# A change to a kernel

A Trainium2 kernel in raw Bass. Each change is traced through the code before it is run; then its result is given, and at the end why.

## The inputs

From the reference program:

~~~python
kernel_name = 'mk_vit_tower_cls_d2_tok_img1024_r4_761f64'
~~~

The reference program's inputs, by name, type and shape:

~~~text
x: float32 [16, 3, 96, 96]
cls_tok: float32 [1, 1, 256]
L0_tok_Wp: float32 [768, 256]
L0_tok_bp: float32 [256]
L0_tok_ln1_g: float32 [768]
L0_tok_ln1_b: float32 [768]
L0_tok_ln2_g: float32 [256]
L0_tok_ln2_b: float32 [256]
L0_attn_Wq: float32 [256, 256]
L0_attn_bq: float32 [256]
L0_attn_Wk: float32 [256, 256]
L0_attn_bk: float32 [256]
L0_attn_Wv: float32 [256, 256]
L0_attn_bv: float32 [256]
L0_attn_Wo: float32 [256, 256]
L0_attn_bo: float32 [256]
L0_ffn_centroids: float32 [8, 256]
L0_ffn_ln_g: float32 [8, 256]
L0_ffn_ln_b: float32 [8, 256]
L0_ffn_w1: float32 [8, 1024, 256]
L0_ffn_b1: float32 [8, 1024]
L0_ffn_w2: float32 [8, 256, 1024]
L0_ffn_b2: float32 [8, 256]
L1_attn_w_q: float32 [256, 256]
L1_attn_w_k: float32 [256, 256]
L1_attn_w_v: float32 [256, 256]
L1_attn_w_o: float32 [256, 256]
L1_ffn_router_w: float32 [256, 8]
L1_ffn_router_b: float32 [8]
L1_ffn_w1: float32 [8, 256, 2048]
L1_ffn_w2: float32 [8, 1024, 256]
~~~

## The kernel

This version passes the check below. Parts that the changes do not touch are left out, as marked.

~~~python
from contextlib import ExitStack
import numpy as np
import concourse.bass as bass
from concourse import mybir
P = 128
IMAGES, CHANNELS, SIDE, PATCH = 16, 3, 96, 16
GRID = SIDE // PATCH
SEQ = GRID * GRID + 1
TOKENS = IMAGES * SEQ
TILES = -(-TOKENS // P)
ROWS = TILES * P
D = 256
DC = D // P
PD = PATCH * PATCH * CHANNELS
PC = PD // P
HEADS, HD = 16, 16
PAIRS = IMAGES // 2
PW = 2 * SEQ
# ... lines 19 to 33 left out
SCALE = HD ** -0.5
# ... lines 35 to 43 left out
def constant_columns():
    p = np.arange(P)[:, None]
    token = np.arange(ROWS).reshape(TILES, P).T
    inv_freq = 1.0 / 10000.0 ** (np.arange(0, HD, 2, dtype=np.float32) / HD)
    angle = np.outer(np.arange(SEQ, dtype=np.float32), inv_freq.astype(np.float32))
    freq = (np.arange(P) % HD) // 2
    sign = np.where(np.arange(P) % 2 == 0, -1.0, 1.0)[:, None]
    q = np.arange(P) % QPAD
    causal = np.where(np.arange(SEQ)[None, :] > q[:, None], NEG, 0.0)
    valid = (token < TOKENS)
    image = np.where(valid, token // SEQ, -1)
    is_patch = valid & (token % SEQ != 0)
    flat = np.arange(ROWS)
    own_block = np.append(np.arange(EXPERTS - 1), LAST_BLOCK)
    tables = {
        "ident": np.eye(P),
        "minus_half": np.full((P, TILES), -0.5),
        "cos": np.cos(angle).T[freq],
# ... lines 62 to 67 stand in the diff
        "pad_slot": np.where(valid, 0, DUMP + token - TOKENS),
        "earlier": np.triu(np.ones((P, P)), 1),
        "ones": np.ones((P, P)),
        "first": (valid[:, :, None] * (EXPERTS - np.arange(EXPERTS))).reshape(P, -1),
        "full": np.broadcast_to(WIN * np.arange(1, 1 + SPILLS), (P, SPILLS)),
        "own_window": np.broadcast_to(WIN * own_block - 1, (P, EXPERTS)),
        "to_spill": np.broadcast_to(WIN * (STATIC - own_block), (P, EXPERTS)),
        "last_slot": WIN * LAST_BLOCK + p,
        "upto": np.broadcast_to(np.tril(np.ones((EXPERTS, EXPERTS))).reshape(-1), (P, EXPERTS * EXPERTS)),
# ... lines 77 to 84 stand in the diff
    for name, table in tables.items():
        where[name] = (at, at + table.shape[1])
        at += table.shape[1]
    join = lambda ts: np.concatenate([np.asarray(t, np.float32) for t in ts.values()], 1)
    return join(tables), join(row_tables), where
CONST, CONST_ROWS, CONST_AT = constant_columns()
CONST_FIRST = P + TILES
def vit_tower(nc, xp, cls_ln2b, Wp, ln1, bp, ln2_g, const, const_rows, wa0, ba0, wo0, bo0, cent, w1_0, w2_0, par_0, b2_0,
              wa1, router, router_b, w1_1, w2_1, out):
    with ExitStack() as ctx:
        def sb(name, shape, dt=F32):
            return ctx.enter_context(nc.sbuf_tensor(name, shape, dt))
        def sem(name):
            return ctx.enter_context(nc.semaphore(name))
        slots_in = nc.dram_tensor("slots_in", [SLOTS, D], F32)
        slots_out = nc.dram_tensor("slots_out", [SLOTS, D], F32)
        slot_row = nc.dram_tensor("slot_row", [P, TILES], F32)
        cst = sb("cst", [P, CONST.shape[1]])
        def table(name, rows=P):
# ... lines 104 to 110 stand in the diff
        earlier_b = sb("earlier_b", [P, P], BF16)
        ones_b = sb("ones_b", [P, P], BF16)
        arena = sb("arena", [P, RING0 * SLOT0])
        late = arena[:, EARLY0 * SLOT0:]
        patches = late[:, 0:TILES * PD].rearrange("p (t d) -> p t d", d=PD)
        wide = late[:, TILES * PD:TILES * PD + IMAGES * D]
        rest = late[:, TILES * PD + IMAGES * D:]
        patchT = wide[:, 0:PC * ROWS].rearrange("p (c n) -> p c n", n=ROWS)
        vD = wide[0:PW].rearrange("p (i d) -> p i d", d=D)
        wp_s = sb("wp_s", [P, PC, D])
# ... lines 121 to 138 left out
        vT = xd_z[:].rearrange("p a t d -> p (a t d)")[:, 0:DC * IMAGES * 2 * SEQ].rearrange(
            "p (c i o k) -> p c i o k", c=DC, i=IMAGES, o=2)
        xT = sb("xT", [P, DC, ROWS])
        oT = sb("oT", [P, DC, ROWS])
        xqb = sb("xqb", [P, TILES, D], BF16)
        xTb = sb("xTb", [P, DC, ROWS], BF16)
# ... lines 145 to 162 left out
        invT = sb("invT", [P, ROWS])
        wsum = sb("wsum", [P, 4])
        wmean = sb("wmean", [P, 4])
        wscale = sb("wscale", [P, 4])
        qk_scale = sb("qk_scale", [P, 1])
        qr, kr = (patches[:].rearrange("p t d -> p (t d)")[:, i * DC * ROWS:(i + 1) * DC * ROWS].rearrange("p (c n) -> p c n", n=ROWS)
                  for i in range(2))
        qW = sb("qW", [P, 2, DC, 2, QPAD])
        pT = rest[0:PW, 0:2 * 8 * P].rearrange("p (b g n) -> p b g n", b=2, g=8)
        vM = rest[0:PW, 2 * 8 * P:2 * 8 * P + 4 * D].rearrange("p (b j d) -> p b j d", b=2, j=2)
        kM = rest[:, 2 * 8 * P + 4 * D:2 * 8 * P + 4 * D + 16 * DC * SEQ].rearrange("p (b c j a k) -> p b c j a k", b=2, c=DC, j=2, a=4)
        sc = sb("sc", [P, 2, 2, 8 * SEQ])
# ... lines 175 to 181 stand in the diff
        gate = sb("gate", [P, TILES])
        r1 = sb("r1", [P, TILES, EXPERTS + 1])
        rsmall = sb("rsmall", [P, TILES])
        hot = sb("hot", [P, TILES + 1, EXPERTS], BF16)
        rank = sb("rank", [P, TILES, EXPERTS])
        cmp = sb("cmp", [P, 2 * TILES * IMAGES])
        nwin = sb("nwin", [P, EXPERTS])
        wend = sb("wend", [P, EXPERTS])
        wbeg = sb("wbeg", [P, EXPERTS])
        winexp = sb("winexp", [P, SPILLS + 3])
# ... lines 192 to 210 left out
        slot_of_token = sc[:].rearrange("p b r n -> p (b r n)")[:, 0:ROWS]
        psum = ctx.enter_context(nc.psum_tensor("psum", [P, 8, 512], F32))
        block = None
        S = {}
        def s(name):
            if name not in S:
                S[name] = sem(name)
            return S[name]
# ... lines 219 to 240 left out
        def loads(sp):
# ... lines 242 to 248 left out
            for dst, src in ((bp_s, bp), (ln2g_s, ln2_g)):
                sp.dma_start(dst[:], src.rearrange("(a d) -> a d", a=1).to_broadcast([P, D])).then_inc(s("in_rows"), 16)
            sp.dma_start(cls_s[:], cls_ln2b[:]).then_inc(s("in_rows"), 16)
            sp.dma_start(cst[:, CONST_FIRST:], const[:, CONST_FIRST:]).then_inc(s("in_const"), 16)
            sp.dma_start(cst_rows[:], const_rows[:]).then_inc(s("in_const"), 16)
# ... lines 254 to 289 left out
        def rows_vector(layer):
            kind, dst = (1, xd) if layer == 0 else (0, x)
            for i in range(ON_SCALAR, TILES):
                nc.vector.tensor_scalar(dst[:, i, :], h[:, i, :], mv[:, i, 0:1], rstd_both[:, kind, i:i + 1],
                                        ALU.subtract, ALU.mult).then_inc(s("rows_normed"), 1)
        def rows_scalar(act, layer):
            kind, dst = (1, xd) if layer == 0 else (0, x)
            act.wait_ge(s("shift_ready"), 1 + 2 * layer)
            for i in range(ON_SCALAR):
                nc.scalar.activation(dst[:, i, :], h[:, i, :], ACT.Identity, bias=shift_both[:, kind, i:i + 1],
# ... lines 300 to 306 left out
        def embed_vector(dve, do):
            nc.vector.memset(zero[:], 0.0).then_inc(s("zeros"), 1)
            do(nc.vector.memset(oT[:], 0.0))
# ... lines 310 to 328 left out
            for stage, i in EMBED_STAGES:
# ... lines 330 to 348 left out
                elif stage == "h":
# ... lines 350 to 352 left out
                    do(nc.vector.tensor_tensor(rstd_of("y", i), rstd_of("y", i), table("is_patch")[:, i:i + 1], ALU.mult))
# ... lines 354 to 370 left out
        def embed_gpsimd(pool):
            pool.wait_ge(s("in_first"), 16)
            for n, (kind, i) in enumerate(EMBED_POWERS):
                k = POWERS_OF[kind]
                pool.wait_ge(s("veps_ready"), n + 1)
                nc.gpsimd.tensor_tensor(rstd3[:, k, i:i + 1], veps3[:, k, i:i + 1], table("minus_half")[:, 0:1],
                                        ALU.pow).then_inc(s("rstd_ready"), 1)
        def two_banks(c):
            b = 2 * (c % 2)
            return psum[:, b:b + 2, :].rearrange("p b n -> p (b n)")[:, 0:ROWS]
# ... lines 381 to 385 left out
        def embed_scalar(act, do):
            act.wait_ge(s("in_embed"), 32)
            for c in range(PC):
                nc.scalar.activation(wpg_s[:, c, :], wp_s[:, c, :], ACT.Copy, scale=ln1_s[:, 0, c:c + 1]).then_inc(s("wpg_ready"), 1)
            for i in range(TILES):
                act.wait_ge(s("patchT_ps"), i + 1)
                nc.scalar.activation(patchT[:, :, i * P:(i + 1) * P], patch_banks(i).rearrange("p (c n) -> p c n", n=P),
                                     ACT.Copy).then_inc(s("patchT"), 1)
                if i == 0:
                    act.wait_ge(s("in_first"), 16)
                    nc.scalar.activation(identb[:], ident, ACT.Copy)
            act.wait_ge(s("in_const"), 32)
            nc.scalar.activation(earlier_b[:], table("earlier"), ACT.Copy)
            nc.scalar.activation(ones_b[:], table("ones"), ACT.Copy)
            nc.scalar.activation(causal_b[:], table("causal"), ACT.Copy).then_inc(s("identb_ready"), 1)
# ... lines 401 to 403 left out
        def turn_embedded_tensor(pe, i):
            pe.wait_ge(s("x_normed"), i + 1)
            for c in range(DC):
                last = nc.tensor.transpose(bank(turned_bank(i))[:, c * P:(c + 1) * P], x[:, i, c * P:(c + 1) * P], ident)
            last.then_inc(s("turned_ps"), 1)
        def turn_embedded_scalar(act, i):
            act.wait_ge(s("turned_ps"), i + 1)
            nc.scalar.activation(xT[:, :, i * P:(i + 1) * P], bank(turned_bank(i))[:, 0:DC * P].rearrange("p (c n) -> p c n", n=P),
                                 ACT.Copy).then_inc(s("turned"), 1)
        def embed_tensor(pe):
# ... lines 414 to 430 left out
            def row_constants(i):
                if i >= 2:
                    pe.wait_ge(s("h_made"), i - 1)
                nc.tensor.matmul(psum[:, 6 + i % 2, 0:D], patch_row[:, i * P:(i + 1) * P], cls_s[:],
# ... lines 435 to 469 left out
        def turn_scalar(act, dst, turned):
            for i in range(TILES):
                act.wait_ge(s("turned_ps"), turned * TILES + i + 1)
                nc.scalar.activation(dst[:, :, i * P:(i + 1) * P], psum[:, i, 0:DC * P].rearrange("p (c n) -> p c n", n=P),
                                     ACT.Copy).then_inc(s("turned"), 1)
        swapped = patches[:].rearrange("p t d -> p (t d)")[:, 2 * DC * ROWS:2 * DC * ROWS + 4 * HALF].rearrange("p (s n) -> p s n", n=HALF)
        def bank(b, parts=P):
            return psum[0:parts, b, :]
        def keep_warm(pe, b, count):
            for _ in range(count):
                nc.tensor.matmul(bank(b)[:, 0:8 * SEQ], identb[:], causal_b[:], start=True, stop=True)
        def attention(layer):
            done = layer * PAIRS
            read = layer * (PAIRS + 2) + 2
# ... lines 484 to 491 left out
            by_key = [("t", p) for p in range(PAIRS)]
# ... lines 493 to 504 left out
            def project_tensor(pe, first=0, end=len(units)):
                for n in range(first, end):
# ... lines 507 to 521 left out
                    if unit[0] == "t":
                        p = unit[1]
                        pe.wait_ge(s("v_read" + L), DC * (p // (PAIRS // 2) + 1))
                        for j in range(2):
                            for c in range(DC):
                                last = nc.tensor.transpose(
                                    unit_psum(n, PW)[:, j * D + c * P:j * D + (c + 1) * P],
# ... lines 529 to 535 left out
            def values_twice(c, half):
                return vT[:, c, half * IMAGES // 2:(half + 1) * IMAGES // 2, :, :]
            def twice(tokens):
                return tokens.rearrange("p (i o k) -> p i o k", o=1, k=SEQ).to_broadcast([P, IMAGES // 2, 2, SEQ])
# ... lines 540 to 550 left out
            def rotate_vector(dve, half):
                images = lambda a: a.rearrange("p (i k) -> p i k", k=SEQ)
                over_images = lambda name: table(name).rearrange("p (o k) -> p o k", o=1).to_broadcast([P, IMAGES // 2, SEQ])
# ... lines 554 to 578 left out
            def project_scalar(act):
                for n, unit in enumerate(units):
# ... lines 581 to 591 left out
                        nc.scalar.activation(rotated_part(turns.index(unit)), unit_psum(n)[:, 0:HALF], ACT.Identity,
                                             bias=ba0_s[:, g, c:c + 1]).then_inc(s("qk_read" + L), 1)
                    if unit[0] == "t":
                        p = unit[1]
                        act.wait_ge(s("unit" + L), n + 1)
                        nc.scalar.activation(vD[:, 2 * p:2 * p + 2, :], unit_psum(n, PW).rearrange("p (j d) -> p j d", d=D),
                                             ACT.Copy).then_inc(s("t_read" + L), 1)
            def scores_psum(buf):
                return psum[:, 2 * buf:2 * buf + 2, 0:8 * SEQ]
            def scores_tensor(pe, p, buf):
# ... lines 602 to 608 stand in the diff
                        rows = slice(64 * j, 64 * j + QPAD)
                        for r in range(2):
                            if layer == 0:
                                block = slice(64 * r, 64 * r + QPAD)
                                nc.tensor.matmul(bank(2 * buf + r)[rows, columns], identb[block, block], causal_b[block, columns],
                                                 start=True, stop=False)
                            last = nc.tensor.matmul(bank(2 * buf + r)[rows, columns], qW[64 * r:64 * r + 64, buf, c, j, :],
                                                    kM[64 * r:64 * r + 64, buf, c, j, :, :].rearrange("p a k -> p (a k)"),
                                                    start=(layer == 1), stop=True)
                last.then_inc(s("sc_ps"), 1)
            def early(p):
                return isinstance(p, int) and p < 2
            def turn_probs_tensor(pe, p, buf):
                pe.wait_ge(s("exp"), done + p + 1)
                if not (isinstance(p, int) and p == 0):
                    pe.wait_ge(s("pT_ready"), done + p)
                for g in range(8):
                    last = nc.tensor.transpose(bank(4 + g // 4, PW)[:, (g % 4) * P:(g % 4 + 1) * P],
                                               prob[:, buf, 2 * g:2 * g + 2, :].rearrange("p a k -> p (a k)"), ident)
                last.then_inc(s("pT_ps"), 1)
            def output_tensor(pe, p, buf):
                pe.wait_ge(s("pT_ready"), done + p + 1)
                pe.wait_ge(s("vM_ready"), done + p + 1)
                dst = bank(6 + buf)
                for g in range(8):
                    r, c, hp = g // 4, (g // 2) % 2, g % 2
                    row = 64 * r + 32 * hp
                    for j in range(2):
# ... lines 637 to 646 stand in the diff
                    project_tensor(pe, 0, LATE + 2)
                    pe.wait_ge(s("t_read" + L), PAIRS)
                    scores_tensor(pe, 0, 0)
                    project_tensor(pe, LATE + 2)
                    scores_tensor(pe, 1, 1)
                else:
                    project_tensor(pe)
                for kind in ("qk", "t", "v"):
                    pe.wait_ge(s(f"{kind}_read" + L), read_count(len(units), kind))
                if layer == 1:
                    keep_warm(pe, 6, 8)
                    scores_tensor(pe, 0, 0)
# ... lines 659 to 670 stand in the diff
                        pe.wait_ge(s("pT_ready"), done + PAIRS)
                    for c in range(DC):
                        if layer == 0:
                            last = nc.tensor.matmul(tile_bank(i), oT[:, c, i * P:(i + 1) * P], wo0_s[:, c, :], start=(c == 0), stop=(c == DC - 1))
                        else:
                            last = nc.tensor.transpose(tile_bank(i)[:, c * P:(c + 1) * P], oT[:, c, i * P:(i + 1) * P], ident)
                    last.then_inc(s("finished" + L), 1)
# ... lines 678 to 685 stand in the diff
                finish(3)
                keep_warm(pe, 5, 4)
                finish(4)
            def softmax_vector(dve, p, buf):
                heads = lambda a: a.rearrange("p r (n k) -> p r n k", k=SEQ)
                dve.wait_ge(s("sc_ps"), done + p + 1)
                nc.vector.reduce_max(smax[:, buf], heads(scores_psum(buf)), AX.X).then_inc(s("smax"), 1)
                dve.wait_ge(s("smax"), done + p + 1)
                if not early(p):
                    dve.wait_ge(s("exp"), done + p - 1)
# ... lines 696 to 714 stand in the diff
                    residual_bias_vector(dve, do)
                else:
# ... lines 717 to 731 stand in the diff
                if not early(p):
                    pool.wait_ge(s("sc_ps"), done + p - 1)
                pair = lambda a: a[:, :, bass.ds(p * PW, PW)].rearrange("p c (j k) -> p c j k", k=SEQ)
                nc.gpsimd.tensor_copy(qW[:, buf, :, :, 0:SEQ], pair(qr))
                for c in range(DC):
                    last = nc.gpsimd.tensor_tensor(
                        kM[:, buf, c, :, :, :],
                        kr[:, c, bass.ds(p * PW, PW)].rearrange("p (j o k) -> p j o k", o=1, k=SEQ).to_broadcast([P, 2, 4, SEQ]),
                        table("head4").rearrange("p (o a u) -> p o a u", o=1, u=1).to_broadcast([P, 2, 4, SEQ]), ALU.mult)
                last.then_inc(s("kM_ready"), 1)
            def gpsimd(pool):
# ... lines 743 to 747 left out
                if layer == 0:
                    add_gpsimd(pool, 1)
                pool.wait_ge(s("rotated") if layer == 0 else s("qk_read" + L), len(turns))
                with pool.Fori(2, PAIRS // 2) as u:
                    for b in range(2):
                        spread_gpsimd(pool, u * 2 + b, b)
            def mask_values_scalar(act, p, buf):
                act.wait_ge(s("o_read"), read + p - 1)
                of_heads = lambda a, odd: a.rearrange("p j (n a d) -> p (j n) a d", a=2, d=HD)[:, :, odd, :]
                for odd in range(2):
# ... lines 758 to 763 stand in the diff
                    if not early(p):
# ... lines 765 to 777 stand in the diff
                act.wait_ge(s("t_read" + L), PAIRS)
                step(0, 0)
                step(1, 1)
                with act.Fori(1, PAIRS // 2 - 1) as u:
                    for b in range(2):
# ... lines 783 to 788 stand in the diff
        def moe(layer):
            L = f"_m{layer}"
            F1 = FF * (1 + layer)
            w1, w2 = (w1_0, w2_0) if layer == 0 else (w1_1, w2_1)
            logit_w = cent_s if layer == 0 else router_s
            HC = F1 // P
            SLOT, EARLY, RING = (SLOT0, EARLY0, RING0) if layer == 0 else (SLOT1, EARLY1, RING1)
            LOOPED, EXTRA, LAST = STATIC % RING, EXPERTS % RING, (EXPERTS - 1) % RING
            def w1_slot(slot):
                return arena[:, slot * SLOT:slot * SLOT + DC * F1]
# ... lines 799 to 808 left out
            def tail_windows(engine, body):
                engine.wait_ge(s("table"), 1 + layer)
                count, pairs = load_count(engine), load_pairs(engine)
                with engine.Fori(0, pairs) as u:
# ... lines 813 to 816 left out
            def logits_tensor(pe):
                def logits(i):
                    pe.wait_ge(s("turned"), (1 + layer) * TILES + i + 1)
                    for c in range(DC):
                        last = nc.tensor.matmul(bank(7)[:, i * EXPERTS:(i + 1) * EXPERTS], xT[:, c, i * P:(i + 1) * P],
# ... lines 822 to 829 left out
                keep_warm(pe, 6, 8)
                pe.wait_ge(s("hot"), 1 + layer)
                ranks = bank(5)[:, 0:(TILES + 1) * EXPERTS]
# ... lines 833 to 837 left out
                keep_warm(pe, 4, 4)
            def route_vector(dve, do):
# ... lines 840 to 845 left out
                logits = bank(7)[:, 0:TILES * EXPERTS].rearrange("p (t e) -> p t e", e=EXPERTS)
# ... lines 847 to 857 left out
                do(nc.vector.tensor_tensor(mark, mark, table("first").rearrange("p (t e) -> p t e", e=EXPERTS), ALU.mult))
# ... lines 859 to 869 left out
                ranks = bank(5)[:, 0:TILES * EXPERTS].rearrange("p (t e) -> p t e", e=EXPERTS)
                do(nc.vector.scalar_tensor_tensor(out=rank[:], in0=ranks, scalar=1.0, in1=picked, op0=ALU.add, op1=ALU.mult))
                for b in range(2):
                    for i in range(TILES):
                        nc.vector.tensor_scalar(chosen[:, i, b * WIN:(b + 1) * WIN], table("slot"), rank[:, i, b:b + 1], None,
                                                ALU.is_equal).then_inc(s("chosen"), 1)
                counts = bank(5)[:, TILES * EXPERTS:(TILES + 1) * EXPERTS]
                c5 = cmp[:, 0:EXPERTS * SPILLS].rearrange("p (e t) -> p e t", t=SPILLS)
                placed = do.post(nc.vector.tensor_tensor(mark, rank[:], per_expert(table("own_window")), ALU.add))
                do(nc.vector.tensor_tensor(c5, counts.rearrange("p (e o) -> p e o", o=1).to_broadcast([P, EXPERTS, SPILLS]),
                                           table("full").rearrange("p (o t) -> p o t", o=1).to_broadcast([P, EXPERTS, SPILLS]), ALU.is_gt))
                do(nc.vector.reduce_sum(nwin[:], c5, AX.X))
                c8 = cmp[:, EXPERTS * SPILLS:EXPERTS * (SPILLS + EXPERTS)].rearrange("p (e f) -> p e f", f=EXPERTS)
                do(nc.vector.tensor_tensor(c8, table("upto").rearrange("p (e f) -> p e f", f=EXPERTS),
# ... lines 884 to 886 left out
                do(nc.vector.scalar_tensor_tensor(out=wbeg[:], in0=wbeg[:], scalar=float(WIN), in1=table("to_spill"), op0=ALU.mult, op1=ALU.add))
# ... lines 888 to 893 left out
                do(nc.vector.tensor_tensor(slot_f[:], slot_f[:], table("pad_slot"), ALU.add))
                nc.vector.tensor_copy(slot_i[:], slot_f[:]).then_inc(s("slots"), 1)
            def tables_vector(dve, do):
                cw = cmp[:, 0:(SPILLS + 2) * EXPERTS].rearrange("p (w e) -> p w e", e=EXPERTS)
                do(nc.vector.tensor_tensor(cw, wend[:].rearrange("p (o e) -> p o e", o=1).to_broadcast([P, SPILLS + 2, EXPERTS]),
                                           table("window").rearrange("p (w o) -> p w o", o=1).to_broadcast([P, SPILLS + 2, EXPERTS]), ALU.is_le))
# ... lines 900 to 912 left out
                dve.sem_inc(s("table"), 1)
# ... lines 914 to 919 left out
                do(nc.vector.reciprocal(gate[:], gate[:]))
# ... lines 921 to 932 left out
            def dispatch_gpsimd(pool):
# ... lines 934 to 937 left out
                for i in range(TILES):
                    pool.indirect_dma_start(out=slots_in[:, :], out_offset=bass.IndirectOffsetOnAxis(ap=slot_i[:, i:i + 1], axis=0),
                                            in_=rows[:, i, :], in_offset=None).then_inc(s("dispatched" + L), 16)
                def store(w, u, b):
                    pool.wait_ge(s("z_ready" + L), w + 1)
                    pool.dma_start(slots_out[bass.ds(w * WIN, WIN), :], zw[:, b, :]).then_inc(s(f"z_stored{b}" + L), 16)
# ... lines 944 to 949 left out
                nc.gpsimd.tensor_tensor(stored[:], table("ones")[0:1, 0:1], table("ones")[0:1, 0:1], ALU.mult).then_inc(s("all_stored"), 1)
                pool.wait_ge(s("all_stored"), layer + 1)
                for i in range(TILES):
                    pool.indirect_dma_start(out=z[:, i, :], out_offset=None, in_=slots_out[:, :],
                                            in_offset=bass.IndirectOffsetOnAxis(ap=slot_gi[:, i:i + 1], axis=0)).then_inc(s(f"z_back{i}"), 16)
            def load_weights(sp, e, slot):
                for dst, src in ((w1_slot(slot), w1), (w2_slot(slot), w2)):
                    sp.dma_start(dst, src[bass.ds(e, 1), :, :].rearrange("e p n -> (e p) n")).then_inc(s(f"w_in{slot}" + L), 16)
# ... lines 958 to 964 left out
            def load_b2(sp, e, b):
                if layer == 0:
                    sp.dma_start(b2_s[:, b, :], b2_0[bass.ds(e, 1), :].to_broadcast([P, D])).then_inc(s(f"b2_in{b}"), 16)
            def weights_sync(sp):
                sp.wait_ge(s("o_ps"), (1 + layer) * PAIRS)
# ... lines 970 to 976 left out
                sp.dma_start(slot_of_token, slot_row.rearrange("p t -> (p t)").rearrange("(a n) -> a n", a=1).to_broadcast([P, ROWS])).then_inc(s("row_in"), 16)
# ... lines 978 to 989 left out
                def load(w, u, b, slot, spilt):
                    e = sp.value_load(winexp_i[0:1, bass.ds(spilt, 1)], min_val=0, max_val=EXPERTS - 1)
                    sp.wait_ge(s("xw_used" + L), u * 2 + EXPERTS)
                    sp.dma_start(xw[:, b, :], slots_in[bass.ds(w * WIN, WIN), :]).then_inc(s(f"xw_in{b}" + L), 16)
                    if layer == 0:
                        sp.wait_ge(s("hid_ready" + L), (w - 1) * FC)
                        sp.dma_start(par_s[:, EXPERTS if b == 1 else STATIC, :], par_0[bass.ds(e, 1), :, :].rearrange("e p n -> (e p) n")).then_inc(s(f"par_in{b}"), 16)
# ... lines 997 to 1001 left out
                sp.wait_ge(s("table"), 1 + layer)
                count, pairs = load_count(sp), load_pairs(sp)
                with sp.Fori(0, pairs) as u:
# ... lines 1005 to 1010 left out
            def turned_rows(b):
                return bank(7 * b)[:, 0:DC * P]
            def expert_tensor(pe):
# ... lines 1014 to 1026 left out
                def hidden(rows, slot, hids):
                    w1v = w1_slot(slot).rearrange("p (k f) -> p k f", f=F1)
                    for f in range(FC):
# ... lines 1030 to 1033 left out
                        for part in range(1 + layer):
                            for k in range(DC):
                                last = nc.tensor.matmul(bank(1 + f % 4)[:, part * WIN:(part + 1) * WIN],
# ... lines 1037 to 1039 left out
                def output(into, slot, hids):
                    w2v = w2_slot(slot).rearrange("p (f n) -> p f n", n=D)
                    for f in range(FC):
                        pe.wait_ge(s("hid_ready" + L), hids + f + 1)
                        last = nc.tensor.matmul(bank(into)[:, 0:D], hid[:, f, :], w2v[:, f, :], start=(f == 0), stop=(f == FC - 1))
# ... lines 1045 to 1080 left out
                for i in range(TILES):
                    nc.tensor.matmul(bank(1 + i)[:, 0:D], in_last[:, i * P:(i + 1) * P], zw_last[:], start=True, stop=True).then_inc(s("y_moe"), 1)
            def expert_vector(dve, do):
                def rows_out(b, turned_count, hids, gains, dst=None):
# ... lines 1085 to 1088 left out
                    dst = xwT[:, b] if dst is None else dst
                    if layer == 0:
                        for c in range(DC):
                            last = nc.vector.tensor_scalar(dst[:, c, :], turned[:, c, :], par_s[:, gains, c:c + 1],
                                                           par_s[:, gains, DC + c:DC + c + 1], ALU.mult, ALU.add)
                    else:
                        last = nc.vector.tensor_copy(dst, turned)
                    last.then_inc(s("xwT_ready" + L), 1)
                def gated(b, acts):
                    for f in range(FC):
                        dve.wait_ge(s("act_ready" + L), acts + f + 1)
                        nc.vector.tensor_tensor(hid[:, f, :], bank(1 + f % 4)[:, WIN:2 * WIN], act_a[:, f % 2, :],
                                                ALU.mult).then_inc(s("hid_ready" + L), 1)
                def rows_back(b, done, stored_count, b2_count):
                    dve.wait_ge(s("win_done" + L), done)
                    if stored_count is not None:
                        dve.wait_ge(s(f"z_stored{b}" + L), stored_count)
                    if layer == 0:
                        dve.wait_ge(s(f"b2_in{b}"), b2_count)
                        nc.vector.tensor_tensor(zw[:, b, :], bank(5 + b)[:, 0:D], b2_s[:, b, :], ALU.add).then_inc(s("z_ready" + L), 1)
                    else:
                        nc.vector.tensor_copy(zw[:, b, :], bank(5 + b)[:, 0:D]).then_inc(s("z_ready" + L), 1)
# ... lines 1111 to 1113 left out
                for e in range(STATIC):
# ... lines 1115 to 1129 left out
                    if e == 2:
                        dve.wait_ge(s("row_in"), 16 + 16 * layer)
                        nc.vector.tensor_scalar(in_last[:].rearrange("k (t p) -> k t p", p=P), slot_of_token.rearrange("k (p t) -> k t p", t=TILES), table("last_slot"), None, ALU.is_equal).then_inc(s("in_last"), 1)
# ... lines 1133 to 1149 left out
                if layer == 0:
                    dve.wait_ge(s("in_moe0"), 48)
                    nc.vector.tensor_tensor(zw_last[:], bank(0)[:, 0:D], b2_last, ALU.add).then_inc(s("z_last"), 1)
                else:
                    nc.vector.tensor_copy(zw_last[:], bank(0)[:, 0:D]).then_inc(s("z_last"), 1)
                    do.until(add_gathered(TILES - 1))
                return add_gathered
            def expert_scalar(act):
                def window(acts, done, gains):
                    for f in range(FC):
                        act.wait_ge(s("hid_ps" + L), acts + f + 1)
                        src = bank(1 + f % 4)[:, 0:WIN]
                        if layer == 0:
                            if f == 0 and done is not None:
                                act.wait_ge(s("win_done" + L), done)
                            last = nc.scalar.activation(hid[:, f, :], src, ACT.Relu, bias=par_s[:, gains, 2 * DC + f:2 * DC + f + 1])
                            last.then_inc(s("hid_ready" + L), 1)
                        else:
                            if done is not None:
# ... lines 1169 to 1190 left out
        def weight_means_vector(dve):
            dve.wait_ge(s("wsum_ps"), 1)
            nc.vector.tensor_scalar(wbar[:], bank(5)[:, 484:500].rearrange("p (a e) -> p a e", e=EXPERTS), -1.0 / D, None,
                                    ALU.mult).then_inc(s("wbar_ready"), 1)
            nc.vector.tensor_scalar(wmean[:], bank(5)[:, 500:504], 1.0 / (D * D), 1e-5, ALU.mult, ALU.max).then_inc(s("wmean_ready"), 1)
        def weight_scales_vector(dve, do):
            dve.wait_ge(s("wmean_ready"), 1)
            do(nc.vector.reciprocal(wscale[:], wmean[:]))
# ... lines 1199 to 1202 left out
            do(nc.vector.tensor_tensor(qk_scale[:], wmean[:, 0:1], wmean[:, 1:2], ALU.mult))
            do(nc.vector.tensor_scalar(qk_scale[:], qk_scale[:], SCALE, None, ALU.mult))
        def quant_weights_vector(dve, do, part):
# ... lines 1206 to 1213 left out
            if part == 2:
                dve.sem_inc(s("wq1_ready"), 1)
        def quant_weights_tensor(pe):
# ... lines 1217 to 1220 left out
            for a, columns in enumerate((cent_s, router_s)):
                for c in range(DC):
                    nc.tensor.matmul(bank(5)[:, 484 + a * EXPERTS:484 + (a + 1) * EXPERTS], table("ones"), columns[:, c, :],
                                     start=(c == 0), stop=(c == DC - 1))
            nc.tensor.matmul(bank(5)[:, 500:504], table("ones"), wsum[:], start=True, stop=True).then_inc(s("wsum_ps"), 1)
        def image_sums(kinds):
            return bank(7)[:, 0:kinds * IMAGES].rearrange("p (a m) -> p a m", m=IMAGES)
        def of_tokens_vector(dve, do, tag, kinds, into):
            dve.wait_ge(s("img_ps" + tag), 1)
            picked = cmp[:, 0:TILES * kinds * IMAGES].rearrange("p (t a m) -> p t a m", a=kinds, m=IMAGES)
            own = table("of_image").rearrange("p (t m) -> p t m", m=IMAGES)
            for a in range(kinds):
                last = do.post(nc.vector.tensor_tensor(picked[:, :, a, :], own, image_sums(kinds)[:, a:a + 1, :].to_broadcast([P, TILES, IMAGES]),
# ... lines 1234 to 1236 left out
        def gains_vector(dve, do, top, scale):
            do(nc.vector.tensor_tensor(amax[:], high[:], scale, ALU.mult))
            do(nc.vector.tensor_scalar(amax[:], amax[:], 1e-5, None, ALU.max))
            inverted = do.post(nc.vector.reciprocal(act_s[:], amax[:]))
# ... lines 1241 to 1260 left out
        def quant_rows_vector(dve, do, add):
# ... lines 1262 to 1274 left out
            do(nc.vector.reciprocal(stat2[:, :, 0], veps[:]))
            nc.vector.tensor_tensor(stat2[:, :, 1], stat2[:, :, 0], mv[:, :, 1], ALU.mult).then_inc(s("stat_x1"), 1)
            for i in range(TILES):
                dve.wait_ge(s("centred_rows"), i + 1)
                extremes = do.post(nc.vector.tensor_reduce(high[:, i:i + 1], x[:, i, :], AX.X, ALU.max, apply_absolute_value=True))
                if i == 1:
                    of_tokens_vector(dve, do, "_x1", 1, tokstat[:, :, 0:1])
                    nc.vector.tensor_scalar(veps_both[:, 1], tokstat[:, :, 0], 1.0 / SEQ, EPS, ALU.mult, ALU.add).then_inc(s("veps_ready"), 1)
# ... lines 1283 to 1288 left out
        def quant_out_vector(dve, do):
# ... lines 1290 to 1298 left out
            for i in range(TILES):
                do.post(nc.vector.tensor_reduce(high[:, i:i + 1], tile_bank(i), AX.X, ALU.max))
                if i == 2:
                    of_tokens_vector(dve, do, "_o1", 2, tokstat[:])
                    do(nc.vector.tensor_scalar(tokstat[:], tokstat[:], 1.0 / SEQ, None, ALU.mult))
# ... lines 1304 to 1319 left out
        def quant_tensor(pe, tag):
            if tag == "_x1":
                pe.wait_ge(s("z_back3"), 16)
            keep_warm(pe, 6, WARM_MATMULS)
            pe.wait_ge(s("stat" + tag), 1)
            statistics = [stat2[:, :, 1]] if tag == "_x1" else [mv[:, :, 0], stat2[:, :, 1]]
            for a, values in enumerate(statistics):
                for i in range(TILES):
                    last = nc.tensor.matmul(image_sums(2)[:, a, :], values[:, i:i + 1].to_broadcast([P, P]),
                                            table("of_image")[:, i * IMAGES:(i + 1) * IMAGES], start=(i == 0), stop=(i == TILES - 1))
            last.then_inc(s("img_ps" + tag), 1)
            keep_warm(pe, 6, WARM_MATMULS)
# ... lines 1332 to 1336 left out
            for i in range(TILES):
# ... lines 1338 to 1343 left out
                if tag == "_x1":
                    keep_warm(pe, 4, 1)
# ... lines 1346 to 1351 left out
        def quant_scalar(act, tag):
            def scaled(i):
                if tag == "_x1":
                    made = nc.scalar.activation(z[:, i, :], x[:, i, :], ACT.Copy, scale=act_s[:, i:i + 1])
# ... lines 1356 to 1358 left out
            def channel_major(i):
                act.wait_ge(s("xqT_ps" + tag), i + 1)
                nc.scalar.activation(xTb[:, :, i * P:(i + 1) * P], turned_bf16(i).rearrange("p (c n) -> p c n", n=P),
                                     ACT.Copy).then_inc(s("xqT" + tag), 1)
            act.wait_ge(s("gain" + tag), 1)
            scaled(1)
            if tag == "_x1":
                nc.scalar.activation(spread[:], inv_s[:].rearrange("p (t o) -> p t o", o=1).to_broadcast([P, TILES, P]),
                                     ACT.Copy).then_inc(s("spread"), 1)
            scaled(3)
            for i in range(TILES):
                channel_major(i)
                if i == 0 and tag == "_x1":
                    act.wait_ge(s("invT_ps"), 1)
                    nc.scalar.activation(invT[:], two_banks(0), ACT.Copy).then_inc(s("invT_ready"), 1)
# ... lines 1374 to 1389 left out
        def _(pool):
            powers = [NORMS]
            def power(kind=0):
                pool.wait_ge(s("veps_ready"), powers[0] + 1)
                nc.gpsimd.tensor_tensor(rstd_both[:, kind], veps_both[:, kind], table("minus_half"), ALU.pow).then_inc(s("rstd_ready"), 1)
# ... lines 1395 to 1445 left out
        def _(dve):
# ... lines 1447 to 1456 left out
            def add_expert(i):
                do.until(add_gathered(i))
                dve.wait_ge(s("y_moe"), i + 1)
                return nc.vector.scalar_tensor_tensor(out=h[:, i, :], in0=bank(1 + i)[:, 0:D], scalar=gate[:, i:i + 1], in1=h[:, i, :],
# ... lines 1461 to 1465 left out
            do(nc.vector.tensor_scalar(rsmall[:], inv_s[:], wmean[:, 3:4], None, ALU.mult))
# ... lines 1467 to 1473 left out
            for i in range(TILES):
                dve.wait_ge(s("y_moe"), TILES + i + 1)
                nc.vector.scalar_tensor_tensor(out=h[:, i, :], in0=bank(1 + i)[:, 0:D], scalar=gate[:, i:i + 1], in1=h[:, i, :],
                                               op0=ALU.mult, op1=ALU.add).then_inc(s("out_ready"), 1)
def kernel(**inputs):
# ... lines 1479 to 1481 left out
    def rows(w):
        return w.reshape(w.shape[0] // P, P, *w.shape[1:]).swapaxes(0, 1)
    def col(v):
        return v.reshape(-1, P).T
    patches = a["x"].reshape(IMAGES, CHANNELS, GRID, PATCH, GRID, PATCH).transpose(0, 2, 4, 3, 5, 1).reshape(IMAGES, SEQ - 1, PD)
    xp = np.zeros((ROWS, PD), np.float32)
    xp[:TOKENS].reshape(IMAGES, SEQ, PD)[:, 1:] = patches
    wq, wk, wv = a["L0_attn_Wq"], a["L0_attn_Wk"], a["L0_attn_Wv"]
    bq, bk, bv = a["L0_attn_bq"], a["L0_attn_bk"], a["L0_attn_bv"]
    e1 = a["L0_ffn_w1"].transpose(0, 2, 1).reshape(EXPERTS, DC, P, FF).transpose(0, 2, 1, 3)
    e2 = a["L0_ffn_w2"].transpose(0, 2, 1).reshape(EXPERTS, FC, P, D).transpose(0, 2, 1, 3)
    f1 = a["L1_ffn_w1"].reshape(EXPERTS, DC, P, 2 * FF).transpose(0, 2, 1, 3)
    f2 = a["L1_ffn_w2"].reshape(EXPERTS, FC, P, D).transpose(0, 2, 1, 3)
    by_expert = lambda v: v.reshape(EXPERTS, -1, P).transpose(0, 2, 1)
    arrays = {
        "xp": rows(xp),
        "cls_ln2b": np.stack([a["cls_tok"].reshape(D), a["L0_tok_ln2_b"]]),
# ... lines 1499 to 1509 left out
        "w1_0": e1.reshape(EXPERTS, P, DC * FF),
        "w2_0": e2.reshape(EXPERTS, P, FC * D),
# ... lines 1512 to 1516 left out
        "w1_1": f1.reshape(EXPERTS, P, DC * 2 * FF),
        "w2_1": f2.reshape(EXPERTS, P, FC * D),
# ... lines 1519 to 1528 left out
    return got.results[0]["out"].reshape(IMAGES, SEQ, D)
~~~

## The check

Each version is built for the chip and then run in the instruction-level simulator with its race detector on. The run must end, and the outputs must be finite and agree with the reference within bounds. A version can fail by a data race, a semaphore race, a deadlock, NaN or inf, wrong values, a read of memory that it has not written, or a refusal by the build. The simulator fills memory that was never written with NaN and refuses most reads of bytes that still belong to an earlier tile.

## Change 1, to the kernel above

~~~diff
--- before.py
+++ after.py
@@ -62,6 +62,7 @@
         "sin": sign * np.sin(angle).T[freq],
         "causal": np.tile(causal, (1, 8)),
         "head4": ((p // HD) % 4 == np.arange(4)[None, :]),
+        "head_sum": (np.arange(46)[None, :] == 14 + p // SEQ),
         "head2": ((p // SEQ) == (np.arange(D)[None, :] // HD) % 2),
         "of_image": (image[:, :, None] == np.arange(IMAGES)).reshape(P, -1),
         "is_patch": is_patch,
@@ -77,8 +78,11 @@
         "slot": np.broadcast_to(1 + np.arange(WIN), (P, WIN)),
         "window": np.broadcast_to(np.arange(SPILLS + 2), (P, SPILLS + 2)),
     }
+    row, chunk = np.arange(P)[None, :], np.arange(DC)[:, None]
+    head_of_row = (8 * (row // 64) + 4 * chunk + 2 * ((row // 32) % 2) + (row // HD) % 2).reshape(-1)
     row_tables = {
         "image_of": (flat // SEQ)[None, :] == np.arange(IMAGES)[:, None],
+        "head_rows": (head_of_row[None, :] == np.arange(IMAGES)[:, None]),
         "patch_row": np.pad(np.stack([(flat % SEQ == 0), (flat % SEQ != 0)]), ((0, IMAGES - 2), (0, 0))),
     }
     where, at = {}, 0
@@ -104,7 +108,7 @@
             a, b = CONST_AT[name]
             return cst[0:rows, a:b]
         cst_rows = sb("cst_rows", CONST_ROWS.shape)
-        image_of, patch_row = cst_rows[:, 0:ROWS], cst_rows[0:2, ROWS:2 * ROWS]
+        image_of, head_rows, patch_row = cst_rows[:, 0:ROWS], cst_rows[:, ROWS:ROWS + DC * P], cst_rows[0:2, ROWS + DC * P:]
         ident = table("ident")
         identb = sb("identb", [P, P], BF16)
         causal_b = sb("causal_b", [P, 8 * SEQ], BF16)
@@ -175,7 +179,7 @@
         prob = sb("prob", [P, 2, HEADS, SEQ])
         hid = prob[:].rearrange("p b n k -> p (b n k)")[:, 0:FC * WIN].rearrange("p (f n) -> p f n", n=WIN)
         smax = sb("smax", [P, 2, 2, 8])
-        srec = sb("srec", [P, DC * PW])
+        srec = sb("srec", [HEADS, 2, PW])
         lg = sb("lg", [P, TILES, EXPERTS])
         lmax = sb("lmax", [P, TILES])
         lexp = sb("lexp", [P, TILES, EXPERTS])
@@ -602,7 +606,7 @@
                 pe.wait_ge(s("kM_ready"), done + p + 1)
                 if not early(p):
                     pe.wait_ge(s("sc_read"), done + p - 1)
-                keep_warm(pe, 2 * buf, 2 + 2 * layer)
+                keep_warm(pe, 2 * buf, 1)
                 for c in range(DC):
                     columns = slice(c * 4 * SEQ, (c + 1) * 4 * SEQ)
                     for j in range(2):
@@ -637,10 +641,18 @@
                         nc.tensor.matmul(dst[row:row + 32, c * PW + j * SEQ:c * PW + (j + 1) * SEQ],
                                          vM[:, buf, j, c * P + row:c * P + row + 32],
                                          pT[:, buf, g, 64 * j:64 * j + SEQ], start=True, stop=True, tile_position=(0, row))
-                    last = nc.tensor.matmul(dst[row:row + 32, (DC + c) * PW:(DC + c + 1) * PW], table("head2", PW)[:, 0:2 * HD],
+                for g in range(8):
+                    last = nc.tensor.matmul(dst[0:32, 2 * DC * PW:(2 * DC + 1) * PW], table("head_sum", PW)[:, 14 - 2 * g:46 - 2 * g],
                                             pT[:, buf, g, :].rearrange("p (j q) -> p j q", j=2)[:, :, 0:SEQ],
-                                            start=True, stop=True, tile_position=(0, row))
+                                            start=(g == 0), stop=(g == 7), tile_position=(0, 0))
                 last.then_inc(s("o_ps"), 1)
+            def raw_taken(pe, p):
+                pe.wait_ge(s("raw"), done + p + 1)
+            def spread_sums_tensor(pe, p, buf):
+                for c in range(DC):
+                    last = nc.tensor.matmul(bank(6 + buf)[:, (DC + c) * PW:(DC + c + 1) * PW], head_rows[:, c * P:(c + 1) * P],
+                                            srec[:, buf, :], start=True, stop=True)
+                last.then_inc(s("rec_ps"), 1)
             def tensor(pe):
                 pe.wait_ge(s("identb_ready"), 1)
                 if layer == 0:
@@ -659,12 +671,22 @@
                     scores_tensor(pe, 1, 1)
                 keep_warm(pe, 6, 10)
                 turn_probs_tensor(pe, 0, 0)
-                with pe.Fori(1, PAIRS // 2) as u:
+                for p in (2, 3):
+                    scores_tensor(pe, p, p % 2)
+                    turn_probs_tensor(pe, p - 1, 1 - p % 2)
+                    if p == 3:
+                        raw_taken(pe, 0)
+                    output_tensor(pe, p - 2, p % 2)
+                    if p == 3:
+                        spread_sums_tensor(pe, 0, 0)
+                with pe.Fori(2, PAIRS // 2) as u:
                     for b in range(2):
                         p = u * 2 + b
                         scores_tensor(pe, p, b)
                         turn_probs_tensor(pe, p - 1, 1 - b)
+                        raw_taken(pe, p - 3)
                         output_tensor(pe, p - 2, b)
+                        spread_sums_tensor(pe, p - 3, 1 - b)
                 def finish(i):
                     pe.wait_ge(s("o_read"), read + min(PAIRS, -(-(i + 1) * P // PW)))
                     if i == TILES - 1:
@@ -678,8 +700,14 @@
                 pe.wait_ge(s("sc_read"), done + PAIRS - 1)
                 finish(0)
                 turn_probs_tensor(pe, PAIRS - 1, 1)
+                raw_taken(pe, PAIRS - 3)
+                spread_sums_tensor(pe, PAIRS - 3, 1)
                 output_tensor(pe, PAIRS - 2, 0)
                 output_tensor(pe, PAIRS - 1, 1)
+                raw_taken(pe, PAIRS - 2)
+                spread_sums_tensor(pe, PAIRS - 2, 0)
+                raw_taken(pe, PAIRS - 1)
+                spread_sums_tensor(pe, PAIRS - 1, 1)
                 finish(1)
                 finish(2)
                 keep_warm(pe, 5, 4)
@@ -696,19 +724,19 @@
                 nc.vector.tensor_tensor(heads(sc[:, buf]), heads(scores_psum(buf)),
                                         smax[:, buf].rearrange("p r (n o) -> p r n o", o=1).to_broadcast([P, 2, 8, SEQ]),
                                         ALU.subtract).then_inc(s("sc_read"), 1)
+            def sums_vector(dve, p, buf):
+                dve.wait_ge(s("o_ps"), done + p + 1)
+                nc.vector.reciprocal(srec[:, buf, :], bank(6 + buf, HEADS)[:, 2 * DC * PW:(2 * DC + 1) * PW]).then_inc(s("srec"), 1)
             def output_vector(dve, p, buf):
-                dve.wait_ge(s("o_ps"), done + p + 1)
-                nc.vector.reciprocal(srec[:], bank(6 + buf)[:, DC * PW:2 * DC * PW]).then_inc(s("srec"), 1)
-                dve.wait_ge(s("srec"), done + p + 1)
+                dve.wait_ge(s("raw"), done + p + 1)
+                dve.wait_ge(s("rec_ps"), done + p + 1)
                 dst = oT[:, :, bass.ds(p * PW, PW)]
-                raw = bank(6 + buf)[:, 0:DC * PW].rearrange("p (c n) -> p c n", n=PW)
-                rec = srec[:].rearrange("p (c n) -> p c n", n=PW)
+                rec = bank(6 + buf)[:, DC * PW:2 * DC * PW].rearrange("p (c n) -> p c n", c=DC)
                 if layer == 0:
-                    nc.vector.tensor_tensor(dst, raw, rec, ALU.mult).then_inc(s("o_read"), 1)
+                    nc.vector.tensor_tensor(dst, rec, dst, ALU.mult).then_inc(s("o_read"), 1)
                 else:
-                    nc.vector.scalar_tensor_tensor(out=dst, in0=raw, scalar=wmean[:, 2:3], in1=rec, op0=ALU.mult,
+                    nc.vector.scalar_tensor_tensor(out=dst, in0=rec, scalar=wmean[:, 2:3], in1=dst, op0=ALU.mult,
                                                    op1=ALU.mult).then_inc(s("o_read"), 1)
-                dve.wait_ge(s("o_read"), read + p + 1)
             def vector(dve, do):
                 if layer == 0:
                     rotate_vector(dve, 0)
@@ -717,15 +745,23 @@
                     project_vector(dve)
                 for p in range(2):
                     softmax_vector(dve, p, p)
-                    nc.vector.memset(srec[:, 0:1], 0.0).then_inc(s("o_read"), 1)
+                    dve.sem_inc(s("o_read"), 1)
                 if layer == 0:
                     rotate_vector(dve, 1)
                 dve.wait_ge(s("o_read"), read)
-                with dve.Fori(1, PAIRS // 2) as u:
+                for p in (2, 3):
+                    softmax_vector(dve, p, p % 2)
+                    sums_vector(dve, p - 2, p % 2)
+                output_vector(dve, 0, 0)
+                with dve.Fori(2, PAIRS // 2) as u:
                     for b in range(2):
                         p = u * 2 + b
                         softmax_vector(dve, p, b)
-                        output_vector(dve, p - 2, b)
+                        sums_vector(dve, p - 2, b)
+                        output_vector(dve, p - 3, 1 - b)
+                output_vector(dve, PAIRS - 3, 1)
+                sums_vector(dve, PAIRS - 2, 0)
+                sums_vector(dve, PAIRS - 1, 1)
                 output_vector(dve, PAIRS - 2, 0)
                 output_vector(dve, PAIRS - 1, 1)
             def spread_gpsimd(pool, p, buf):
@@ -758,6 +794,10 @@
                     last = nc.scalar.activation(of_heads(vM[:, buf], odd), of_heads(vD[:, bass.ds(p * 2, 2), :], odd), ACT.Copy,
                                                 scale=table("head2", PW)[:, odd * HD:odd * HD + 1])
                 last.then_inc(s("vM_ready"), 1)
+            def raw_scalar(act, p, buf):
+                act.wait_ge(s("srec"), done + p + 1)
+                nc.scalar.activation(oT[:, :, bass.ds(p * PW, PW)], bank(6 + buf)[:, 0:DC * PW].rearrange("p (c n) -> p c n", c=DC),
+                                     ACT.Copy).then_inc(s("raw"), 1)
             def scalar(act):
                 def step(p, buf):
                     act.wait_ge(s("sc_read"), done + p + 1)
@@ -765,13 +805,13 @@
                         act.wait_ge(s("pT_ps"), done + p - 1)
                     nc.scalar.activation(prob[:, buf].rearrange("p n k -> p (n k)"), sc[:, buf].rearrange("p r n -> p (r n)"), ACT.Exp,
                                          scale=SCALE if layer == 0 else qk_scale[:, 0:1]).then_inc(s("exp"), 1)
+                    if not early(p):
+                        raw_scalar(act, p - 2, buf)
                     if not (isinstance(p, int) and p == 0):
                         mask_values_scalar(act, p - 1, 1 - buf)
                     if isinstance(p, int) and p == PAIRS - 1:
                         mask_values_scalar(act, p, buf)
                     act.wait_ge(s("pT_ps"), done + p + 1)
-                    if not early(p):
-                        act.wait_ge(s("o_ps"), done + p - 1)
                     nc.scalar.activation(pT[:, buf], psum[0:PW, 4:6, :].rearrange("p b (g n) -> p (b g) n", n=P),
                                          ACT.Copy).then_inc(s("pT_ready"), 1)
                 project_scalar(act)
@@ -783,6 +823,8 @@
                         step(u * 2 + b, b)
                 step(PAIRS - 2, 0)
                 step(PAIRS - 1, 1)
+                raw_scalar(act, PAIRS - 2, 0)
+                raw_scalar(act, PAIRS - 1, 1)
             return tensor, vector, gpsimd, scalar, swap_sync
         attn0 = attention(0)
         attn1 = attention(1)
~~~

### Trace

1. The diff, hunk by hunk.
 - Tables: `head_sum` [P, 46] joins `tables`; `head_rows` [16, 256] joins `row_tables` between `image_of` and `patch_row`; the `cst_rows` slices follow.
 - `srec` changes from [P, DC*PW] to [16, 2, PW].
 - `scores_tensor`: `keep_warm` count becomes 1.
 - `output_tensor`: the sums go to rows 0:32, columns 2*DC*PW to (2*DC+1)*PW of bank 6+buf, accumulated over g. New `raw_taken` waits on `raw`; `spread_sums_tensor` writes columns DC*PW to 2*DC*PW and increments `rec_ps`.
 - Tensor loop: trips p=2,3 peeled, then Fori(2,4), then a tail.
 - Vector: `sums_vector`, a new `output_vector`, `sem_inc` in place of a memset, a peeled loop and tail.
 - Scalar: `raw_scalar` copies raw output into `oT`; the `o_ps` wait before the pT copy goes.

2. Shapes. SEQ=37, PW=74, DC=2, PAIRS=8, TOKENS=592, TILES=5, ROWS=640. In a 512-column bank: raw 0:148, spread reciprocals 148:296, sums 296:370. All fit. `head_sum` slice 14-2g:46-2g has 32 columns; at g=7 it is 0:32, at g=0 14:46. Element m of slice g is column 14-2g+m, set when 14-2g+m = 14 + p//SEQ, so m = 2g + p//SEQ. For p<74 that gives heads 2g and 2g+1. Rows 16..31 get zero and are not read: `bank(6 + buf, HEADS)` covers rows 0:16.

3. `head_rows`. The row tables are stacked with 16 rows. `head_of_row` broadcasts row [1,128] with chunk [2,1] to 256 entries, c-major. Its formula is 8r + 4c + 2hp + (row//16)%2, and `output_tensor` uses g = 4r+2c+hp with head 2g+odd, so the mapping agrees. `cst_rows[0:2, ROWS + DC*P:]` has 640 columns if `patch_row` is the last row table, which it is. `first` columns of `cst`: the new table falls after `minus_half`, inside `CONST_FIRST:`; `where` offsets are computed from the table order. `head_rows` as a bool joins via float32.

4. Operand legality. Spread matmul: lhsT `head_rows` [16,128], rhs `srec[:, buf, :]` [16,74], output 128 x 74, K=16 at partition 0. Both are float32. Sum matmul: lhsT [74,32], rhs [74,2,37], output [32,74], tile position (0,0); K=74 spans three row quadrants, as with the other matmuls at (0,row). `start=(g == 0)`.

5. Do the PSUM flags survive? The order in `output_tensor` is all raw matmuls, each start=True and stop=True, then the eight sums. The first sum clears bits of bank 6+buf in quadrant 0; the raw data stays, since the Trainium skill's PSUM page says only bits are cleared. No other matmul into that bank and quadrant lies between the eight sums, so they add. The spread writes follow later with start=True to other columns, and both sums and raw are done by then.

6. Counts on `raw`, layer 0 (done=0). Scalar step p issues `raw_scalar(p-2)` for p≥2: raw reaches 1 in step 2, 6 in step 7, then 7 and 8. `raw_scalar(q)` waits `srec` ≥ q+1, which `sums_vector` raises after `o_ps` ≥ q+1. PE `raw_taken(q)` asks q+1. Layer 1 adds 8 to each. The writer of each count is one engine in order.

7. Is there a deadlock cycle? PE: scores 0 and 1, turn 0; p=2: scores(2) needs `kM_ready` 3 and `sc_read` 1; turn(1) needs exp 2 and pT_ready 1; output(0) needs pT_ready 1 and vM_ready 1. p=3: scores(3), turn(2) needs exp 3 and pT_ready 2; raw_taken(0); output(1); spread(0).
 Scalar step 2: sc_read 3, pT_ps 1, exp(2), raw(0) needs srec 1, from o_ps 1, from PE trip 2, which needs scores(2), turn(1). Then mask_values(1) waits `o_read` ≥ read+1-1 = read = 2, which the vector supplies early. Then pT_ps 3.
 DVE: softmax 2, sums(0), softmax 3 (sc_ps 4; p=3 not early, exp ≥ 2), sums(1) waits o_ps 2. PE output(1) needs vM_ready 2, from mask(1) in scalar step 2, after raw(0). Those complete. Then output_vector(0) needs rec_ps 1, from spread(0) after output(1).
 Scalar step 3: exp(3) needs sc_read 4; raw(1) needs srec 2; mask(2) waits o_read ≥ read+1, from output_vector(0). PE loop p=4: scores(4) needs kM_ready 5 and sc_read 3; turn(3) needs exp 4, pT_ready 3; raw_taken(1); output(2) needs vM_ready 3, spread(1). DVE p=4: softmax 4 needs exp 3; sums(2); output_vector(1) waits rec_ps 2. It advances.

8. Tail. PE: finish(0) waits o_read ≥ read + min(8, ceil(128/74)=2) = read+2, before turn(7). DVE by the end of Fori, p=7, does softmax(7), sums(5), output_vector(4), so o_read reaches read+5, which is enough. PE has spread(4) in trip p=7; then spread(5), output(6), output(7). DVE tail: output_vector(5) needs rec_ps 6; sums(6), sums(7). Scalar step 6: raw(4), mask(5) needs o_read read+4; step 7: raw(5), mask(6) needs read+5, mask(7) needs read+6, meaning output_vector(5) done, which needs raw 6 and PE spread(5). PE reaches spread(5) after turn(7), which needs exp 8 and pT_ready 7, both earlier than mask(7). output(7) then gets vM_ready 8. raw(6), raw(7) follow step 7; `srec` 7 and 8 come from sums(6), sums(7), which need o_ps 7 and 8. No cycle.

9. Bank reuse without the removed `o_ps` wait. pT[buf] at step p is overwritten while output(p-2) could read it; `raw_scalar(p-2)` waits srec p-1, which follows o_ps p-1, so that wait is carried. Bank 6+buf: output(p-2) at trip p writes the bank that held pair p-4. `output_vector(p-4)` must have read columns 148:296 first, and sums too. PE waits in that trip: `raw_taken(p-3)` gives sums(p-3) done. In DVE order, sums(p-3) at trip p-1 precedes output_vector(p-4) in the same trip. So is output_vector(p-4) known done? `vM_ready` ≥ done+p-1 is required by output(p-2), and mask(p-2) waited o_read ≥ read + p-3, that is output_vector(p-4) done. That closes it by a semaphore chain. At the tail output(7) writes bank 7: vM_ready 8 carries o_read read+6, output_vector(5) done. output(6): read+5, pair 4 done.

10. PE/engine collisions within a bank. spread(p-3) writes bank 6+(1-b) after `raw_taken(p-3)`, so raw copy and reciprocal of that bank are done. During it DVE does sums(p-2) in the other bank. raw(p-2) reads bank 6+b after srec; does PE write that bank meanwhile? Next PE write there is spread(p-2), gated by raw_taken(p-2). DVE's reciprocal precedes the raw copy through `srec`. output_vector reads after rec_ps. At the tail, output(7) goes to bank 7 while bank 6 is read: different banks. Each tail spread is gated.

11. keep_warm writes. In layer 1 `keep_warm(pe, 6, 10)` comes before turn(0), bank 6 then last read in layer 0 or by projections, gated by the read counts. `finish(3)` and `finish(4)` tile banks are unseen; finish(4) waits o_read read+8. `keep_warm(pe, 5, 4)` precedes finish(3): unaltered.

12. `srec` buffer reuse: sums(p) writes srec[buf], last read by spread(p-2). sums(p) follows o_ps p+1; on PE, is spread(p-2) complete before output(p)? Trip p+2: spread(p-2) was issued in trip p+1, before output(p), and the Trainium skill's TensorE page says matmuls complete in program order. For the tail, sums(7) reads after output(7); spread(5) precedes output(6). Closed.

13. `oT` writes: `raw_scalar` writes columns q*74, `output_vector` waits raw, rewrites in place with two inputs rec (PSUM) and dst (SBUF): one PSUM input. The `oT` zero memset of layer 0 is by DVE, before `srec`. In layer 1 raw_scalar overwrites oT that layer 0's finish read; scalar is far later, past the layer-0 `finished`. Columns 592:640 remain zero.

14. The removed memset incremented `o_read` on completion; `dve.sem_inc` now does so from the sequencer. Does any waiter take those two counts as completion evidence? `mask_values_scalar` for p=0,1 waits read-2+1 and read; mask writes vM[buf], and the first use in layer 1 needs layer-0 output(6), (7) finished, already carried by output_vector. DVE waits `o_read` ≥ read itself. Layer 1's two sem_incs could mix with output_vector(7)'s pending increment: its waiters then? The removed `dve.wait_ge(s("o_read"), read + p + 1)` serialised these. Layer 0's output_vector(6) and (7) both increment `o_read` from one in-order engine, and finish waits on them.

15. Semaphore race for that mix: wait o_read ≥ read+8 = 10 in layer 0 finish(4); layer 1's sem_inc comes only after project and softmax of layer 1, which depend on finish. Hence no alternative increments meet the wait. Inside a layer, both sem_incs precede `dve.wait_ge(o_read, read)`, and output_vector increments come after it. Consecutive output_vector(6), (7) are same-engine increments on disjoint columns.

16. `sc` and `slot_of_token`, `hid` aliases are untouched. No users of `srec` other than those in the diff are printed. Space shrinks: 592 bytes per partition stays against 592 for `srec`; `head_sum` adds 184 bytes and `head_rows` 1 KiB.

17. Weighing. Every wait traced has a matching increment, and orders were found for banks, `srec`, `pT` and `oT`. The riskiest new access is output(p-2) into the bank last read by output_vector(p-4); it is closed by `act.wait_ge(s("o_read"), read + p - 1)` through `vM_ready`. Residual risk lies in the unprinted lines. The forecast is a pass.

Verdict before the run: it passes the check (chance of passing: 73 in 100).

### Result

The version passed the check. It also gave the right result on a Trainium2 chip.

## Why change 1 passed

A near version failed with a data race:

~~~text
PsumBankConflict: PSUM bank conflict (core 0): Activation READ(psum) and the earlier DVE READ(psum) both use PSUM bank 6, partitions 0-31, and nothing orders them: the earlier instruction is DVE instruction #126 and engine Activation is only synchronized with DVE instructions through #125.
Prior Instruction I-4745 : DVE Reciprocal wait:S[o_ps]>=1 out=[dt.float32@srec_set:[[148, 16], [1, 74]]] in=[dt.float32@psum_set+3368:[[4096, 16], [1, 74]]]  update:S[srec]++1
[cut]
~~~

From that version to this one (the hunks that bear on the fault; 5 others are left out):

~~~diff
--- before.py
+++ after.py
@@ -648,6 +647,7 @@
                                             start=(g == 0), stop=(g == 7), tile_position=(0, 0))
                 last.then_inc(s("o_ps"), 1)
+            def raw_taken(pe, p):
+                pe.wait_ge(s("raw"), done + p + 1)
             def spread_sums_tensor(pe, p, buf):
-                pe.wait_ge(s("srec"), done + p + 1)
                 for c in range(DC):
                     last = nc.tensor.matmul(bank(6 + buf)[:, (DC + c) * PW:(DC + c + 1) * PW], head_rows[:, c * P:(c + 1) * P],
@@ -791,5 +796,5 @@
                 last.then_inc(s("vM_ready"), 1)
             def raw_scalar(act, p, buf):
-                act.wait_ge(s("o_ps"), done + p + 1)
+                act.wait_ge(s("srec"), done + p + 1)
                 nc.scalar.activation(oT[:, :, bass.ds(p * PW, PW)], bank(6 + buf)[:, 0:DC * PW].rearrange("p (c n) -> p c n", c=DC),
                                      ACT.Copy).then_inc(s("raw"), 1)
~~~

The place that could most easily break is bank `6 + buf`, which two engines read once `output_tensor` has raised `o_ps`. VectorE's `sums_vector` takes the reciprocal of columns 296:370 in rows 0:16. ScalarE's `raw_scalar` copies columns 0:148 of all 128 rows. The columns are disjoint, but bank and quadrant 0 are shared.

In the passing version `raw_scalar` waits for `act.wait_ge(s("srec"), done + p + 1)`. The reciprocal raises that semaphore on completion, so the two reads run one after the other. `spread_sums_tensor` is then called only after `raw_taken`, which waits for the ScalarE copy, so TensorE writes the bank when both readers have finished.

In the near version `raw_scalar` waited only for `o_ps`, the semaphore that the reciprocal I-4745 also waits on. The message names that pair: an Activation READ against a DVE READ on bank 6, partitions 0-31. Its offset 3368 is 6*512 + 296, the sums columns.

The deciding rule is the PSUM page's: two engines on one bank and quadrant collide, reads against reads included. The message agrees.

The near version's spread waited for `srec` and not for the raw copy. Whether another wait ordered its TensorE write after that copy cannot be told from the hunks shown, and the message does not show that pair. The near version's chip result: not run.

The trace in hindsight. Step 10 decided it: "DVE's reciprocal precedes the raw copy through `srec`", with the spread gated by `raw_taken`. That is the line whose absence failed the near version. Step 17 ranked another access as riskiest, output(p-2) over the bank read by output_vector(p-4). Its closing chain through `vM_ready` recounts correctly.

Step 16 is false in "Space shrinks": `srec` stays at 592 bytes per partition, while `head_sum` adds 184 and `head_rows` adds 1,024, so use grows by 1,208 bytes.

Step 11, on the tile banks of `finish`, and step 13, on how far ScalarE runs behind layer 0's `finished`, rested partly on left-out lines. The pass settles in the simulator that those left no fault, and the build settles the space.

To carry over. When a change splits one engine's reading of a PSUM bank between VectorE and ScalarE, check that one reader is ordered after the other's completion (here by the wait on `srec`) and not merely after the same producer, since disjoint columns of one bank and quadrant still collide. Then check that the next TensorE write there waits for the last reader.
